# A change to a kernel

A Trainium2 kernel in raw Bass. Each change is traced through the code before it is run; then its result is given, and at the end why.

## The inputs

The reference program's inputs, by name, type and shape:

~~~text
L0_attn_x: float32 [1, 2048, 128]
L0_attn_Wq: float32 [128, 128]
L0_attn_bq: float32 [128]
L0_attn_Wk: float32 [128, 128]
L0_attn_bk: float32 [128]
L0_attn_Wv: float32 [128, 128]
L0_attn_bv: float32 [128]
L0_attn_Wo: float32 [128, 128]
L0_attn_bo: float32 [128]
L0_ffn_router_w: float32 [16, 128]
L0_ffn_gate_up_proj: float32 [16, 128, 256]
L0_ffn_down_proj: float32 [16, 128, 128]
L0_ffn_shared_gate_w: float32 [512, 128]
L0_ffn_shared_up_w: float32 [512, 128]
L0_ffn_shared_down_w: float32 [128, 512]
L0_c: float32 [1, 128]
L0_wmod: float32 [128, 768]
L1_attn_Wk: float32 [128, 16]
L1_attn_Wv: float32 [128, 16]
L1_attn_Wq: float32 [8, 128, 16]
L1_attn_Wp: float32 [128, 128]
L1_attn_bp: float32 [128]
L1_ffn_W_r: float32 [128, 128]
L1_ffn_W_k: float32 [128, 128]
L1_ffn_W_v: float32 [128, 128]
L1_ffn_mu_r: float32 [128]
L1_ffn_mu_k: float32 [128]
L1_c: float32 [1, 128]
L1_wmod: float32 [128, 768]
~~~

## The kernel

This version passes the check below. Parts that the changes do not touch are left out, as marked.

~~~python
import concourse.bass as bass
from concourse import mybir
from contextlib import ExitStack
F32 = mybir.dt.float32
BF16 = mybir.dt.bfloat16
U32 = mybir.dt.uint32
I32 = mybir.dt.int32
ALU = mybir.AluOpType
ACT = mybir.ActivationFunctionType
AX = mybir.AxisListType
S = 2048
CH = 512
EPS = 1e-5
NEG = -1e30
LEAD = {(L, u): 5 if L == 0 or u == 7 else 4 if u > 4 else 3 for L, n in ((0, 16), (1, 8)) for u in range(n)}
MOST = (3, 5)
LAG = 1
STORED = (16 * 7, 16 * 5)
LOADED = {"k": 96, "q": 192, "k1": 48, "q1": 96}
PARTS = {("k", c): 2 for c in range(4)} | {("q", 0): 2}
PICKED = (("k", 0), ("q", 0))
PART_OF = {"k": (0, 1, 2, 0, 1, 0), "q": (0, 0, 0, 1, 1, 2)}
GROUPS = ((0, 12, 0, 28), (12, 16, 28, 20))
NT = 48
SLOTS = (16, 8)
UNITS = ([(c, q) for c in range(4) for q in range(4)], [(c, q) for c in range(4) for q in range(2)])
DCOLS = (8, 16)
QUADS = (4, 2)
STEPS0 = 256
PO = {n: i + 1 for i, n in enumerate(("ones", "k1", "mh", "id0", "id", "h0", "va", "idb", "mq0", "mq",
                                      "it0", "it1", "ub0", "xp0", "ub"))}
SCALED = {n: i + 1 for i, n in enumerate(("wo", "bo", "bp", "wp", "wvv", "dn"))}
def kts(L, u):
    return 16 if L == 0 else 4 * (UNITS[1][u][0] + 1)
def first_col(L, u, kt):
    return 0 if L == 0 else max(0, 128 * (kt - 4 * UNITS[1][u][0]))
def score_tiles(L, u):
    if L == 0:
        pairs = [(qt, kb) for kb in range(4) for qt in range(4)] if u == 0 else [(qt, kb) for qt in range(4) for kb in range(4)]
        return [(qt, pair, kb) for qt, kb in pairs for pair in range(2)]
    return [(qt, pair, kb) for qt in range(4) for kb in range(UNITS[1][u][0] + 1) for pair in range(2)]
class Plan:
    def __init__(self):
        self.order, self.turn, self.used, self.over, self.full, self.fills = [], {}, {}, {}, {}, {}
        self.slot, self.split_eng, self.xh_prev, self.pv = {}, {}, {}, {}
        self.wide, self.masks = set(), {}
        self.xb = self.pvs = self.s_next = self.t_next = self.tails = 0
        self.xh_key = [None, None]
        self.n_eng = {"dv": 0, "po": 0}
        self.gate = {}
    def stage(self, *a):
        self.order.append(a)
    def take(self, key, bank, over=(), filled=True):
        n = self.used.get(bank, 0)
        self.used[bank] = n + 1
        if filled:
            self.full[key] = self.fills[bank] = self.fills.get(bank, 0) + 1
        self.turn[key] = (bank, n)
        if over:
            self.over[key] = [(b, self.used.get(b, 0)) for b in over]
    def next_t(self):
        self.t_next += 1
        return f"T{(self.t_next - 1) % 3}"
    def norm(self, st, c):
        if st in (0, 3):
            self.xh_prev[st, c] = self.xh_key[c % 2]
        self.stage("norm", st, c)
    def turn_h(self, st, c, bank, over=()):
        self.take(("turn", st, c), bank, over)
        if st in (0, 3):
            self.xh_key[c % 2] = ("turn", st, c)
        self.stage("turn", st, c)
    def project(self, kind, c, bank, half=None):
        self.slot[kind, c] = len(self.slot)
        self.take((kind, c), bank)
        self.stage("project", kind, c, half)
    def split(self, kind, c, eng):
        self.n_eng[eng] += 1
        self.split_eng[kind, c] = (eng, self.n_eng[eng])
        self.stage("split", kind, c)
def make_plan():
    P = Plan()
    loads = []
    def load_slabs():
        while loads:
            kind, c = loads.pop(0)
            if (kind, c) not in PICKED:
                P.stage("load", kind, c, 0)
    def load_rest(*chunks):
        for kind, c in chunks:
            P.stage("load", kind, c, 1)
    def project(kind, c, bank):
        P.project(kind, c, bank)
    def split(kind, c, eng):
        P.split(kind, c, eng)
        loads.append((kind, c))
    later, after, light = {}, {}, {}
    ready = {}
    def at(step, *fns, book=later):
        for fn in fns:
            book.setdefault(step, []).append(fn)
    def at_side(step, *fns):
        at(step, *fns, book=light)
    def beside(key, *a):
        P.take((key,) + a, P.next_t())
        P.stage(key, *a)
    def next_s():
        P.s_next += 1
        return f"S{(P.s_next - 1) % 2}"
    def between(key, *a):
        b = next_s()
        P.take((key,) + a, b, (b + "a", b + "b"))
        if key in ("up", "m1"):
            P.gate[(key,) + a] = len(P.gate) + 1
        P.stage(key, *a)
    def project_q(c, half):
        if half == 0:
            P.project("q", c, P.next_t(), half)
        else:
            P.stage("project", "q", c, half)
            P.split("q", c, "po")
            at_side(16 * c + 2, lambda: P.stage("load", "q", c, 0))
    def scaled_weights():
        beside("bias_v")
        P.stage("scale")
        for c in range(4):
            P.xb += 1
            P.stage("bias0", c)
    def route(s, c, wait=3):
        at_side(s, lambda: P.stage("stats", 1, c))
        at_side(s + 0.5, lambda: P.norm(1, c))
        at(s + wait, lambda: P.turn_h(1, c, P.next_t()))
        at(s + wait + 1, lambda: beside("logits", c))
        at_side(s + wait + 1.5, lambda: P.stage("top", c))
        at_side(s + wait + 2, lambda: P.stage("prep", c))
    def sort(s, g):
        t0, t1 = GROUPS[g][:2]
        at(s, lambda: beside("rank", g))
        for i, t in enumerate((1, 1.5, 2, 2.5, 3, 4)):
            at_side(s + t, lambda i=i: P.stage("place", g, i))
        for k, t in enumerate(range(t0, t1)):
            at_side(s + 3 + k / 2, lambda t=t: P.stage("scatter", g, t))
        for k in range(SLOTS[g]):
            at_side(s + 4.5 + k * (0.5 if g else 0.75), lambda k=k: P.stage("fetch", g, k, P.pvs))
        s += 4 + (t1 - t0) // 2
        at_side(s, lambda: P.stage("sorted", g))
        return s + 2
    def experts(s, g, pace):
        n = GROUPS[g][3] // 2
        def m0(p):
            if p < n:
                beside("m0", g, p)
        def m1(p):
            if 0 <= p < n:
                between("m1", g, p)
        def m2(p):
            if 0 <= p < n:
                beside("m2", g, p)
                for k in (2 * p + SLOTS[g], 2 * p + 1 + SLOTS[g]):
                    if k < GROUPS[g][3]:
                        P.stage("fetch", g, k, P.pvs)
# ... lines 162 to 167 left out
    def shared(s, c, apart):
        for bl in range(4):
            at(s + apart * bl, lambda bl=bl: between("up", c, bl))
        at(s + 4 * apart, lambda: between("down", c))
    def setup1(s, c):
        def accept():
            P.stage("accept", c)
            P.stage("stats", 2, c)
        def turn():
            P.turn_h(2, c, P.next_t())
            P.xb += 1
            P.stage("bias1", c)
        def rows():
            for kind in ("q1", "k1"):
                project(kind, c, P.next_t())
            for kind in ("q1", "k1"):
                split(kind, c, "dv")
            load_slabs()
            ready[c] = now[0] + (4 if c == 3 else 3)
        def values():
            beside("v1", c)
            P.stage("v1_copy", c)
# ... lines 190 to 195 left out
    def mix(s, c):
        def turn():
            P.turn_h(3, c, P.next_t())
            at_side(now[0] + 1, lambda: P.stage("mix_x", c))
            at(now[0] + 2, lambda: beside("mix_k", c), lambda: beside("mix_r", c), book=after)
            at(now[0] + 4, lambda: beside("mix_v", c), book=after)
        at_side(s + 1, lambda: P.stage("stats", 3, c))
        at_side(s + 3, lambda: P.norm(3, c))
        at(s + 5, turn, book=after)
    def after_chunk(L, c, t):
# ... lines 206 to 209 left out
        elif c == 2:
# ... lines 211 to 213 left out
            s = experts(s, 0, 1)
            for i, wait in enumerate((0, 2, 5)):
                at_side(s + wait, lambda i=i: P.stage("gather", i))
            shared(s - 1, 1, 1)
# ... lines 218 to 246 left out
    for kind, pair, bank in (("k", 0, "S0a"), ("q", 0, "S0b"), ("k", 1, "S1b"), ("q", 1, "S1a")):
# ... lines 248 to 256 left out
    def values(c):
        P.take(("v", c), ("O", "T2")[c % 2])
        P.stage("values", c)
# ... lines 260 to 274 left out
    def may_begin(L, u):
        return L == 0 or ready.get(UNITS[1][u][0], now[0] + 1) <= now[0]
    def may_score():
        if si[0] >= len(tiles):
            return False
        return may_begin(*tiles[si[0]][:2])
    def emit_s():
        if not may_score():
            return
        t = tiles[si[0]]
        si[0] += 1
        L, u = t[:2]
        between("s", *t)
        if si[0] == len(tiles) or tiles[si[0]][:2] != (L, u):
            P.stage("neg", L, u)
            def neg_turn():
                P.take(("neg", L, u), P.next_t())
                P.stage("neg_turn", L, u)
                out[L, u] = 1
            urgent.append((now[0] + 2, neg_turn))
    def tail(d):
        banks = ("O", "T0", "O", "T1", "T0", "O") + ("S0a", "S1a", "T2", "S0b", "S1b", "T0", "T1", "O") * 4
        parts = ("os", "o_turn", "w_turn", "y", "norm", "turn", "mix_x", "mix_k", "mix_r", "mix_v")
        for j in range(4):
            if 0 <= d - j < len(parts):
                part = parts[d - j]
                if part not in ("os", "norm", "mix_x"):
                    b = banks[P.tails]
                    P.take(("tail", part, j), b, (b[:2],) if b[0] == "S" else ())
                    P.tails += 1
                P.stage("tail", part, j)
    def finish(L, u):
        c, quad = UNITS[L][u]
        last = quad == QUADS[L] - 1
        if (L, u) == units[-1]:
            for d in range(3, 13):
                tail(d)
            return
        P.stage("os", L, u)
        def o_turn():
            (between if L == 1 and u < 6 else beside)("o_turn", L, u)
            if last:
                at(now[0] + (2 if u < 15 else 1), w_turn)
        def w_turn():
            beside("w_turn", L, c)
            at(now[0] + 1, y)
        def y():
            P.take(("y", L, c), P.next_t())
            P.stage("y", L, c, P.xb)
            after_chunk(L, c, now[0])
        at(now[0] + 2, o_turn)
# ... lines 326 to 358 left out
    def do_light(half=0):
        for k in sorted(k for k in light if k <= now[0] + half):
            for fn in light.pop(k):
                fn()
    def do_later():
        if urgent and urgent[0][0] <= now[0]:
            urgent.pop(0)[1]()
            return
        for book in (later, after):
            k = min(book, default=now[0] + 1)
            if k <= now[0]:
                fn = book[k].pop(0)
                if not book[k]:
                    book.pop(k)
                fn()
                return
    def rate(L, J):
        k = 0
        for J2 in range(J, min(J + 24, len(steps))):
            due = sum(n for n, s0, of in zip(many, starts, units) if s0 - LEAD[of] <= J2 and may_begin(*of))
            k = max(k, -(-(due - si[0]) // (J2 - J + 1)))
        return min(k, MOST[L]) if may_score() else 0
# ... lines 381 to 395 left out
        elif i in (5, 7, 9, 11, 13, 15):
# ... lines 397 to 409 left out
        elif i in (25, 27, 29, 31):
# ... lines 411 to 419 left out
        L, u, _ = steps[min(J, len(steps) - 1)]
# ... lines 421 to 460 left out
    def __init__(self, engine, own):
        self.engine, self.own, self.n, self.met = engine, own, 0, {}
    def wait_ge(self, sem, value):
        if self.met.get(sem.name, 0) < value:
            self.engine.wait_ge(sem, value)
            self.met[sem.name] = value
    def tick(self, instruction):
        instruction.then_inc(self.own, 1)
        self.n += 1
    def settle(self):
        self.wait_ge(self.own, self.n)
def adaln_two_layers(nc, A, out):
    ctx = ExitStack()
    P = make_plan()
    order, turn = P.order, P.turn
    with ctx:
        def sb(name, shape, dt=F32):
            return ctx.enter_context(nc.sbuf_tensor(name, shape, dt))
        def pb(name, shape):
            return ctx.enter_context(nc.psum_tensor(name, shape, F32))
        def sem(name):
            return ctx.enter_context(nc.semaphore(name))
# ... lines 483 to 490 left out
        hT = sb("hT", [128, 1 + S])
        xh = sb("xh", [128, 8, 128])
        PT = [sb(f"PT{i}", [128, 1024]) for i in range(4)]
# ... lines 494 to 510 left out
        idf = sb("idf", [128, 128])
# ... lines 512 to 518 left out
        XP = sb("XP", [128, 16, 128])
        OH = sb("OH", [128, 16, 16])
        OHb = sb("OHb", [128, 16, 16], BF16)
        Ub = sb("Ub", [128, 128], BF16)
        onesb = sb("onesb", [128, 128], BF16)
        LT = sb("LT", [128, 16, 16])
        iti = sb("iti", [128, 33], I32)
        itf = sb("itf", [128, 33])
        k128 = sb("k128", [128, 16])
        posu = sb("posu", [128, 16], U32)
        idxu = sb("idxu", [128, NT], U32)
        sgT, suT = sb("sgT", [128, CH]), sb("suT", [128, CH])
        sdT = sb("sdT", [128, 4, 128])
        wk1, wv1 = sb("wk1", [128, 16]), sb("wv1", [128, 16])
        wq1 = sb("wq1", [128, 128])
        wp1 = sb("wp1", [128, 128])
        wr, wkk, wvv = (sb(n, [128, 128]) for n in ("wr", "wkk", "wvv"))
        mur, muk, omr, omk = (sb(n, [128, 1]) for n in ("mur", "muk", "omr", "omk"))
        desc = sb("desc", [128, 16])
        cc = sb("cc", [128, 2])
        csg = sb("csg", [128, 2])
        cs = sb("cs", [128, 2])
        mc = sb("mc", [128, 2, 4])
        gB = sb("gB", [128, 4, 128])
        gH = sb("gH", [128, 2, 128])
        rows = sb("rows", [128, 2, 128])
        half_score = sb("half_score", [128, 16])
        kv = sb("kv", [128, 584])
        rk = sb("rk", [128, 208])
        rt = sb("rt", [128, 12, 16])
        lg, eq, wv_ = (rt[:, 4 * i:4 * i + 4, :] for i in range(3))
        lm = sb("lm", [128, 16])
        wm = sb("wm", [128, 4])
        Sb = {r: pb(r, [128, 2, CH]) for r in ("S0", "S1")}
        BANK = {r: pb(r, [128, CH])[:, :] for r in ("T0", "T1", "T2", "O")}
# ... lines 554 to 556 left out
        sorted_x = [nc.dram_tensor(f"sorted_x{g}", [GROUPS[g][3] * 128, 128], F32).ap() for g in range(2)]
        sorted_y = [nc.dram_tensor(f"sorted_y{g}", [GROUPS[g][3] * 128, 128], F32).ap() for g in range(2)]
        scratch = {n: nc.dram_tensor(f"rows_{n}", [3, 16 if n == "k1" else 128, S], BF16).ap() for n in ("q", "k", "q1", "k1")}
# ... lines 560 to 565 left out
        XS = Vf[:, 0:3584].rearrange("p (i n) -> p i n", n=128)
# ... lines 567 to 571 left out
        mt = Kf[:, 0:20 * CH].bitcast(F32).rearrange("p (a n) -> p a n", n=CH)
# ... lines 573 to 576 left out
        F_SPLIT = {0: PT[0][:, 0:CH], 1: PT[0][:, CH:], 2: Os[:, 0, :]}
        def split_memory(kind, c):
            n = P.slot[kind, c]
            rows = 16 if kind == "k1" else 128
            if n < 3:
                return n, 0, F_SPLIT[n][0:rows], PT[1 + n][0:rows, 0:768].bitcast(BF16).rearrange("p (s n) -> p s n", s=3)
            first = 3 if n % 2 else 4
            return 3 + n % 2, (n - first) // 2, qf[0:rows, n % 2, :], q3[0:rows, n % 2, :, :]
# ... lines 585 to 587 left out
        po_const, dv_const, late_made = sem("po_const"), sem("dv_const"), sem("late_made")
# ... lines 589 to 595 left out
        low_parts = {"dv": sem("low_parts_dv"), "po": sem("low_parts_po")}
# ... lines 597 to 612 left out
        mix_x_act, mix_xk, mix_xr, mix_kk, mix_out, stored = (
            sem(n) for n in ("mix_x_act", "mix_xk", "mix_xr", "mix_kk", "mix_out", "stored"))
        xd = A["L0_attn_x"].rearrange("a (t p) n -> p (a t) n", p=128)
        off = lambda v: bass.IndirectOffsetOnAxis(ap=v, axis=0)
        def col(v):
            return v.rearrange("(n a) -> n a", a=1)
        def hc(c, a=0, b=CH):
            return hT[:, 1 + CH * c + a:1 + CH * c + b]
        def x_hat(s, t):
            return XP[:, t, :] if s in (1, 2) else xh[:, t % 8, :]
        def four(c):
            return slice(4 * c, 4 * c + 4)
        def global_unit(L, u):
            return u + 16 * L
        def step_no(L, j):
            return j + STEPS0 * L
        def shift_rows(L, u, h4):
            c, quad = UNITS[L][u]
            if L == 0:
                first = 64 * (h4 % 2) + 48
                return Qs[first:first + 3, 2 * quad + h4 // 2, CH * c:CH * c + CH]
            return Q1[96:99, 4 * quad + h4, CH * c:CH * c + CH]
        def tile(v, j):
            return v[:, 128 * j:128 * j + 128]
        def load_q(e, c, par, heads, loaded):
            cols = slice(CH * c, CH * c + CH)
            for j, part in enumerate((0, 0, 0, 1, 1, 2)):
                r0 = 64 * par + 8 * j
                src = scratch["q"][part, :, cols].rearrange("(d two h) n -> two d h n", two=2, h=8)[par]
                e.dma_start(Qs[r0:r0 + 8, heads, cols], src[:, heads, :]).then_inc(loaded, 16)
        def late_loads():
            return ((woT[:, :], A["L0_attn_Wo"]),
                    (boB[:, :], A["L0_attn_bo"].partition_broadcast(128)),
                    (bpB[:, :], A["L1_attn_bp"].partition_broadcast(128)),
                    (rwT[:, :], A["L0_ffn_router_w"]),
                    (sgT[:, :], A["L0_ffn_shared_gate_w"]), (suT[:, :], A["L0_ffn_shared_up_w"]),
                    (sdT[:, :, :], A["L0_ffn_shared_down_w"].rearrange("(b f) h -> f b h", f=128)),
                    (wk1[:, :], A["L1_attn_Wk"]), (wv1[:, :], A["L1_attn_Wv"]),
                    (wq1[:, :], A["L1_attn_Wq"].rearrange("c d q -> c (d q)")),
                    (wp1[:, :], A["L1_attn_Wp"]),
                    (wr[:, :], A["L1_ffn_W_r"]), (wkk[:, :], A["L1_ffn_W_k"]), (wvv[:, :], A["L1_ffn_W_v"]),
                    (mur[:, :], col(A["L1_ffn_mu_r"])), (muk[:, :], col(A["L1_ffn_mu_k"])))
        LD_W1 = 16 * 16
        def w_of(g, k):
            return Wt[g][k % SLOTS[g]]
        def two_before(g, p):
            return (g, p - 2) if p >= 2 else (0, GROUPS[0][3] // 2 - 2 + p) if g else None
        def two_tiles(v):
            return v.rearrange("p (k n) -> p k n", k=2)
        def pe_program(e):
            pe = Program(e, None)
            def opened(key):
                b, n = turn[key]
                pe.wait_ge(bank_free[b], n)
                for other, m in P.over.get(key, ()):
                    pe.wait_ge(bank_free[other], m)
                return BANK[b], bank_full[b]
            def done(key):
                b, n = turn[key]
                pe.wait_ge(bank_free[b], n + 1)
            def rows_in(c, quad, pair, kb):
                for kind, chunk in (("k", kb), ("q", c)):
                    if chunk == 0 and quad == 0:
                        done(("pick", kind, pair))
                    else:
                        pe.wait_ge(rows_loaded[kind, chunk, int(quad > 0 and (kind, chunk) in PARTS)], LOADED[kind])
            for name, *a in order:
# ... lines 680 to 786 left out
                elif name == "neg_turn":
                    L, u = a
                    U = global_unit(L, u)
# ... lines 790 to 796 left out
                elif name == "st":
# ... lines 798 to 805 left out
                    U = global_unit(L, u)
# ... lines 807 to 876 left out
                elif name == "tail" and ("tail",) + tuple(a) in turn:
                    part, j = a
                    bank, full = opened(("tail", part, j))
                    out_ = bank[:, 0:128]
                    if part == "o_turn":
                        done(("o_more", j) if j else ("o", 1, 7))
                        e.transpose(out_, tile(Os[:, 1, :], j), idf[:, :]).then_inc(full, 1)
                    elif part == "w_turn":
                        done(("tail", "o_turn", j))
                        e.transpose(out_, vw[:, 1, j, :], idf[:, :]).then_inc(full, 1)
                    elif part == "y":
                        done(("tail", "w_turn", j))
                        e.matmul(out_, tile(vwT[:, 1, :], j), wp1[:, :], start=True, stop=True).then_inc(full, 1)
                    elif part == "turn":
                        pe.wait_ge(ln_normed[3], 3 + j + 1)
                        e.transpose(out_, x_hat(3, 12 + j), idf[:, :]).then_inc(full, 1)
                    elif part == "mix_k":
                        pe.wait_ge(mix_xk, 3 + j + 1)
                        e.matmul(out_, wkk[:, :], tile(mt[:, 6, :], j), start=True, stop=True).then_inc(full, 1)
                    elif part == "mix_r":
                        pe.wait_ge(mix_xr, 3 + j + 1)
                        e.matmul(out_, tile(mt[:, 5, :], j), wr[:, :], start=True, stop=True).then_inc(full, 1)
                    else:
                        pe.wait_ge(mix_kk, 3 + j + 1)
                        e.matmul(out_, tile(mt[:, 7, :], j), wvv[:, :], start=True, stop=True).then_inc(full, 1)
                elif name == "logits":
                    (c,) = a
                    bank, full = opened(("logits", c))
                    done(("turn", 1, c))
                    pe.wait_ge(ld_w1, LD_W1)
                    for j in range(4):
                        m = e.matmul(bank[:, 16 * j:16 * j + 16], hc(c, 128 * j, 128 * j + 128), rwT[:, :], start=True, stop=True)
                    m.then_inc(full, 1)
                elif name == "up":
                    c, bl = a
                    done(("turn", 1, c))
                    pe.wait_ge(ld_w1, LD_W1)
                    _, full = opened(("up", c, bl))
                    two = Sb[turn["up", c, bl][0]]
                    e.matmul(two[:, 0, :], sgT[:, 128 * bl:128 * bl + 128], hc(c), start=True, stop=True).then_inc(gate_made, 1)
                    e.matmul(two[:, 1, :], suT[:, 128 * bl:128 * bl + 128], hc(c), start=True, stop=True).then_inc(full, 1)
                elif name == "down":
                    (c,) = a
# ... lines 920 to 970 left out
                elif name == "mix_k":
                    (c,) = a
                    bank, full = opened(("mix_k", c))
                    pe.wait_ge(mix_xk, c + 1)
                    e.matmul(bank[:, :], wkk[:, :], mt[:, 5 * (c % 2) + 1, :], start=True, stop=True).then_inc(full, 1)
                elif name == "mix_r":
                    (c,) = a
                    bank, full = opened(("mix_r", c))
                    pe.wait_ge(mix_xr, c + 1)
                    for j in range(4):
                        m = e.matmul(bank[:, 128 * j:128 * j + 128], mt[:, 5 * (c % 2), 128 * j:128 * j + 128], wr[:, :], start=True, stop=True)
# ... lines 982 to 990 left out
        def dv_program(e):
            dv = Program(e, dv_own)
            def filled(key):
                b, n = turn[key]
                dv.wait_ge(bank_full[b], P.full[key])
                return BANK[b], bank_free[b]
            def done(key):
                b, n = turn[key]
                dv.wait_ge(bank_free[b], n + 1)
            def passed(key):
                b, n = turn[key]
                dv.wait_ge(bank_full[b], P.full[key])
# ... lines 1003 to 1013 left out
            for name, *a in order:
# ... lines 1015 to 1064 left out
                elif name == "split":
                    kind, c = a
                    eng, k = P.split_eng[kind, c]
                    if eng == "dv":
# ... lines 1069 to 1073 left out
                        dv.settle()
                        e.tensor_tensor(parts[:, 2, :], f, parts[:, 1, :], ALU.subtract).then_inc(low_parts["dv"], 1)
                elif name == "pick" and a[0] == "q":
                    kind, pair = a
                    bank, free = filled(("pick", kind, pair))
                    e.tensor_copy(Qs[0:112, pair, 0:CH], bank[0:112, :]).then_inc(free, 1)
                elif name == "tail":
                    part, j = a
                    t = 12 + j
                    if part == "os" and j:
                        dv.wait_ge(pv_done, P.pv["tail", j])
                        if j == 1:
                            done(("o", 1, 7))
# ... lines 1087 to 1097 left out
                        e.tensor_tensor(vw[:, 1, j, 64:128].rearrange("p (g d) -> p g d", d=16), Mq[:, :, 0:16],
                                        rl[:, 1, 4 * j:4 * j + 4].unsqueeze(2).to_broadcast([128, 4, 16]), ALU.mult).then_inc(free, 1)
                    elif part == "y":
                        bank, free = filled(("tail", part, j))
                        dv.wait_ge(x_biased, P.xb)
                        e.tensor_tensor(xs[:, t, :], xs[:, t, :], bank[:, 0:128], ALU.add).then_inc(free, 1)
                        done(("tail", part, j))
                        dv.tick(e.bn_stats(st[:, t, :], xs[:, t, :]))
                        dv.settle()
                        e.bn_aggr(mv[:, t, :], st[:, t, :]).then_inc(ln_stats[3], 1)
                    elif part == "norm":
                        dv.wait_ge(ln_scale[3], 3 + j + 1)
                        if j == 0:
                            passed(("turn", 3, 1))
                        e.tensor_scalar(x_hat(3, t), xs[:, t, :], mv[:, t, 0:1], rs[:, t:t + 1], ALU.subtract, ALU.mult).then_inc(ln_normed[3], 1)
                    elif part == "mix_x":
                        hp = hT[:, CH * 3 + 128 * j:CH * 3 + 128 * j + 128]
                        for i, w, made in ((1, omk, mix_xk), (0, omr, mix_xr)):
                            dv.wait_ge(mix_x_act, 6 + 2 * j + 2 - i)
                            v = tile(mt[:, 5 + i, :], j)
                            e.scalar_tensor_tensor(v, hp, w[:, 0:1], v, ALU.mult, ALU.add).then_inc(made, 1)
                    elif part == "mix_v":
                        bank, free = filled(("tail", part, j))
                        done(("tail", "mix_r", j))
                        v = tile(mt[:, 9, :], j)
                        e.scalar_tensor_tensor(v, tile(mt[:, 8, :], j), 1.0, bank[:, 0:128], ALU.add, ALU.mult).then_inc(free, 1)
                        done(("tail", part, j))
                        e.tensor_tensor(xs[:, t, :], xs[:, t, :], v, ALU.add).then_inc(mix_out, 1)
                elif name == "s":
                    L, u, qt, pair, kb = a
                    _, free = filled(("s",) + tuple(a))
                    two = Sb[turn[("s",) + tuple(a)][0]]
                    n = CH if L == 0 or kb < UNITS[1][u][0] else 128 * (qt + 1)
                    h0 = 4 * qt + 2 * pair
                    e.tensor_reduce(mx[:, u % 2, h0:h0 + 2, kb], two[:, :, 0:n], AX.X, ALU.max).then_inc(free, 1)
                elif name == "neg":
# ... lines 1134 to 1136 left out
                    U = global_unit(L, u)
# ... lines 1138 to 1166 left out
                elif name == "top":
# ... lines 1168 to 1174 left out
                    dv.settle()
                    dv.wait_ge(late_made, 2)
                    dv.tick(e.tensor_tensor(wv_, eq, b4(desc[:, :].unsqueeze(1)), ALU.mult))
                    dv.settle()
# ... lines 1179 to 1292 left out
        def ac_program(e):
            ac = Program(e, None)
            def filled(key):
                b, n = turn[key]
                ac.wait_ge(bank_full[b], P.full[key])
                return BANK[b], bank_free[b]
            def done(key):
                b, n = turn[key]
                ac.wait_ge(bank_free[b], n + 1)
            def passed(key):
                b, n = turn[key]
                ac.wait_ge(bank_full[b], P.full[key])
            e.dma_start(cc[:, 0:1], A["L0_c"].rearrange("a n -> n a")).then_inc(ld_c, 16)
            e.dma_start(cc[:, 1:2], A["L1_c"].rearrange("a n -> n a")).then_inc(ld_c, 16)
            e.dma_start(wm_sb[0][:, 0:256], A["L0_wmod"][:, 0:256]).then_inc(ld_wa, 16)
            ups = []
            for name, *a in order:
                if name == "silu":
                    ac.wait_ge(ld_c, 32)
                    e.activation(csg[:, :], cc[:, :], ACT.Tanh, scale=0.5).then_inc(silu_half, 1)
                elif name == "turn":
                    s, c = a
                    bank, free = filled(("turn", s, c))
                    done(("mod", 0 if s == 0 else 1))
                    layer, k = s // 2, 2 * (s % 2)
                    e.activation(hc(c), bank, ACT.Identity, bias=mc[:, layer, k:k + 1], scale=mc[:, layer, k + 1:k + 2]).then_inc(free, 1)
                elif name == "project" and a[2] != 0:
                    kind, c, _ = a
                    bank, free = filled((kind, c))
                    slot, k, f, parts = split_memory(kind, c)
                    ac.wait_ge(rows_stored[slot], 16 * k)
                    n_rows = 16 if kind == "k1" else 128
                    if kind == "q":
                        ac.wait_ge(bq_scaled, 1)
                        e.activation(f, bank, ACT.Identity, bias=bqs[:, :], scale=8.0 ** -0.5).then_inc(free, 1)
                    elif kind == "k":
                        ac.wait_ge(ld_w0, 64)
                        e.activation(f, bank, ACT.Identity, bias=bk[:, :], scale=1.0).then_inc(free, 1)
                    else:
                        e.activation(f, bank[0:n_rows], ACT.Copy, scale=1.0 if kind == "k1" else 128.0 ** -0.5).then_inc(free, 1)
                    done((kind, c))
                    e.activation(parts[:, 0, :], f, ACT.Copy).then_inc(high_part, 1)
                elif name == "pick" and a[0] == "k":
                    kind, pair = a
                    bank, free = filled(("pick", kind, pair))
                    e.activation(Ks[0:112, pair, 0:CH], bank[0:112, :], ACT.Copy).then_inc(free, 1)
                elif name == "values":
                    (c,) = a
                    bank, free = filled(("v", c))
                    e.activation(Va[:, four(c), :, 0:8], bank.rearrange("p (t h d) -> p t h d", t=4, h=16), ACT.Copy).then_inc(free, 1)
                elif name == "gates":
                    bank, free = filled(("gates",))
                    e.activation(gf, bank, ACT.Copy).then_inc(free, 1)
                elif name == "bias_v":
                    bank, free = filled(("bias_v",))
                    e.activation(bvb[:, :], bank[:, 0:128], ACT.Copy).then_inc(free, 1)
                elif name == "rows":
                    bank, free = filled(("rows",))
                    e.activation(rows[:, 0, :], bank[:, 0:128], ACT.Copy)
                    e.activation(rows[:, 1, :], bank[:, 128:256], ACT.Copy, bias=1.0).then_inc(free, 1)
                elif name == "neg_turn":
                    L, u = a
                    bank, free = filled(("neg", L, u))
                    U = global_unit(L, u)
                    if U >= 2:
                        ac.wait_ge(shift_in[(U - 2) % 4], 64 * ((U - 2) // 4 + 1))
                    e.activation(nrow[:, U % 2, :], bank.bitcast(BF16)[0:12, 0:CH], ACT.Copy).then_inc(free, 1)
                elif name == "st":
                    L, j, u, kt, pair = a
                    J = step_no(L, j)
                    lo = first_col(L, u, kt)
                    if (L, j, pair) in P.wide:
                        _, free = filled(("st", L, j, 2 * pair))
                        ac.wait_ge(pv_done, J - 1)
                        both = PT[(2 * j + pair) % 4][:, :].rearrange("p (i n) -> p i n", i=2)[:, :, lo:CH]
                        e.activation(both, Sb[turn["st", L, j, 2 * pair][0]][:, :, lo:CH], ACT.Exp).then_inc(free, 1)
                        continue
                    for i in range(2):
                        bank, free = filled(("st", L, j, 2 * pair + i))
                        if J >= 2:
                            ac.wait_ge(pv_done, J - 1)
                        e.activation(PT[(2 * j + pair) % 4][:, CH * i + lo:CH * i + CH], bank[:, lo:CH], ACT.Exp).then_inc(free, 1)
                elif name == "tail":
                    part, j = a
                    if part == "os" and j == 0:
                        ac.wait_ge(pv_done, P.pv["tail", 0])
                        passed(("o_turn", 1, 5))
                        e.activation(Os[:, 1, :], Ob, ACT.Copy).then_inc(bank_free["O"], 1)
                    elif part == "w_turn":
                        bank, free = filled(("tail", part, j))
                        passed(("y", 1, 1))
                        e.activation(tile(vwT[:, 1, :], j), bank[:, 0:128], ACT.Copy).then_inc(free, 1)
                    elif part == "turn":
                        bank, free = filled(("tail", part, j))
                        e.activation(hc(3, 128 * j, 128 * j + 128), bank[:, 0:128], ACT.Identity, bias=mc[:, 1, 2:3], scale=mc[:, 1, 3:4]).then_inc(free, 1)
                    elif part == "mix_x":
                        done(("tail", "turn", j))
                        done(("mix_v", 1))
                        ac.wait_ge(mix_out, 2)
                        e.activation(tile(mt[:, 6, :], j), hc(3, 128 * j, 128 * j + 128), ACT.Copy, scale=muk[:, 0:1]).then_inc(mix_x_act, 1)
                        e.activation(tile(mt[:, 5, :], j), hc(3, 128 * j, 128 * j + 128), ACT.Copy, scale=mur[:, 0:1]).then_inc(mix_x_act, 1)
                    elif part == "mix_k":
                        bank, free = filled(("tail", part, j))
                        v = tile(mt[:, 7, :], j)
                        e.activation(v, bank[:, 0:128], ACT.Relu).then_inc(free, 1)
                        done(("tail", part, j))
                        e.activation(v, v, ACT.Square).then_inc(mix_kk, 1)
                    elif part == "mix_r":
                        bank, free = filled(("tail", part, j))
                        e.activation(tile(mt[:, 8, :], j), bank[:, 0:128], ACT.Tanh, scale=0.5).then_inc(free, 1)
                elif name == "os":
                    L, u = a
                    U = global_unit(L, u)
                    ac.wait_ge(pv_done, P.pv[L, u])
                    if U >= 2:
                        passed(("o_turn",) + (((0, U - 2) if U - 2 < 16 else (1, U - 18))))
                    e.activation(Os[:, u % 2, :], Ob, ACT.Copy).then_inc(bank_free["O"], 1)
                elif name == "w_turn":
                    L, c = a
# ... lines 1412 to 1414 left out
                    elif L == 1:
                        passed(("y", 0, c + 2))
                    e.activation(vwT[:, c % 2, :], bank, ACT.Copy).then_inc(free, 1)
                elif name == "o_turn":
                    L, u = a
                    if L == 0:
                        bank, free = filled(("o_turn", L, u))
                        if u >= 2:
                            ac.wait_ge(vw_made, u - 1)
                        e.activation(om[:, u % 2, :, :], bank.rearrange("p (x w) -> p x w", w=32)[:, :, 0:9], ACT.Copy).then_inc(free, 1)
                elif name == "y":
                    L, c, _ = a
                    if L == 0:
                        bank, free = filled(("y", L, c))
                        e.activation(vw[:, c % 2, :, :].rearrange("p q n -> p (q n)"), bank, ACT.Copy).then_inc(free, 1)
                elif name == "logits":
                    (c,) = a
                    bank, free = filled(("logits", c))
                    if c:
                        ac.wait_ge(one_hot, c)
                    e.activation(lg, bank[:, 0:64].rearrange("p (t n) -> p t n", t=4), ACT.Copy).then_inc(free, 1)
                elif name == "prep":
                    (c,) = a
                    ac.wait_ge(one_hot, c + 1)
                    e.activation(half_score[:, four(c)], lm[:, four(c)], ACT.Tanh, scale=0.5).then_inc(score, 1)
                elif name == "rank":
                    (g,) = a
                    bank, free = filled(("rank", g))
                    if g:
                        ac.wait_ge(expert_rows, g)
                    e.activation(rk[:, :], bank[:, 0:208], ACT.Copy).then_inc(free, 1)
                elif name == "up":
                    c, bl = a
                    ac.wait_ge(gate_made, P.gate["up", c, bl])
                    if ups:
                        done(("up",) + ups[-1])
                    ups.append((c, bl))
                    e.activation(bsg, Sb[turn["up", c, bl][0]][:, 0, :], ACT.Tanh, scale=0.5).then_inc(gate_tanh, 1)
                elif name == "m0":
                    g, p = a
                    bank, free = filled(("m0", g, p))
                    if two_before(g, p):
                        passed(("m1",) + two_before(g, p))
                    e.activation(hS[p % 2], bank[:, 0:256], ACT.Copy).then_inc(free, 1)
                elif name == "m1":
                    g, p = a
                    ac.wait_ge(gate_made, P.gate["m1", g, p])
                    if two_before(g, p):
                        done(("m1",) + two_before(g, p))
                    e.activation(tS[p % 2], Sb[turn["m1", g, p][0]][:, 0, 0:256], ACT.Tanh, scale=0.5).then_inc(gate_tanh, 1)
                elif name == "m2":
                    g, p = a
                    bank, free = filled(("m2", g, p))
                    e.activation(XS[:, 2 * p:2 * p + 2, :], two_tiles(bank[:, 0:256]), ACT.Copy, scale=0.5).then_inc(free, 1)
                elif name == "mix_x":
                    (c,) = a
# ... lines 1471 to 1474 left out
                    if c >= 2:
                        done(("mix_v", c - 2))
                        ac.wait_ge(mix_out, c - 1)
                    ac.wait_ge(late_made, 4)
                    ac.wait_ge(po_const, PO["h0"])
# ... lines 1480 to 1490 left out
        def po_program(e):
            po = Program(e, po_own)
            def done(key):
                b, n = turn[key]
                po.wait_ge(bank_free[b], n + 1)
            def passed(key):
                b, n = turn[key]
                po.wait_ge(bank_full[b], P.full[key])
# ... lines 1499 to 1502 left out
            e.memset(mh[:, :], -0.5).then_inc(po_const, 1)
            e.memset(idf[:, :], 0.0).then_inc(po_const, 1)
            po.wait_ge(po_const, PO["id0"])
            e.affine_select(out=idf[:, :], in_=idf[:, :], compare_op=ALU.not_equal, fill=1.0, base=0, pattern=[[-1, 128]],
                            channel_multiplier=1).then_inc(po_const, 1)
            e.memset(hT[:, 0:1], 0.0).then_inc(po_const, 1)
            e.memset(Va[:, :, :, 8:9], 1.0).then_inc(po_const, 1)
            for name, *a in order:
# ... lines 1511 to 1518 left out
                elif name == "split":
                    kind, c = a
                    eng, k = P.split_eng[kind, c]
                    if eng == "po":
# ... lines 1523 to 1527 left out
                        po.settle()
                        e.tensor_tensor(parts[:, 2, :], f, parts[:, 1, :], ALU.subtract).then_inc(low_parts["po"], 1)
                elif name == "st" and (a[0], a[1], a[4]) in P.masks:
                    L, j, u, kt, pair = a
# ... lines 1532 to 1544 left out
                elif name == "constants":
                    po.wait_ge(po_const, PO["id"])
                    e.tensor_copy(idb[:, :], idf[:, :]).then_inc(po_const, 1)
                elif name == "late_pool":
                    e.memset(mq[:, :], 0.0).then_inc(po_const, 1)
# ... lines 1550 to 1561 left out
                elif name == "late_constants":
                    e.memset(V1[:, :, :], 1.0).then_inc(late_made, 1)
                    for n in range(16):
                        m = e.memset(desc[:, n:n + 1], float(16 - n))
                    m.then_inc(late_made, 1)
                    po.wait_ge(po_const, PO["ub"])
                    po.tick(e.memset(LT[:, :, :], 1.0))
                    e.tensor_copy(itf[:, :], iti[:, :]).then_inc(late_made, 1)
                    po.wait_ge(late_made, 3)
                    e.tensor_scalar(k128[:, :], itf[:, 0:16], 128.0, None, ALU.mult)
                    po.settle()
                    e.affine_select(out=LT[:, :, :], in_=LT[:, :, :], compare_op=ALU.is_gt, fill=0.0, base=0, pattern=[[1, 16], [-1, 16]],
                                    channel_multiplier=0)
                    po.wait_ge(ld_w1, LD_W1)
                    e.tensor_scalar(omr[:, :], mur[:, :], -1.0, 1.0, ALU.mult, ALU.add)
                    e.tensor_scalar(omk[:, :], muk[:, :], -1.0, 1.0, ALU.mult, ALU.add).then_inc(late_made, 1)
                elif name == "broadcast":
                    po.wait_ge(silu_done, 1)
                    po.wait_ge(dv_const, 1)
                    for l in range(2):
                        m = e.tensor_scalar(cb[:, l, :], onesf[:, :], cs[:, l:l + 1], None, ALU.mult)
                    m.then_inc(cb_made, 1)
                    po.wait_ge(ld_v, 32)
                    e.tensor_scalar(bvb[:, :], onesf[:, :], bv[:, 0:1], None, ALU.mult).then_inc(bv_made, 1)
                elif name == "gate_values":
                    done(("gates",))
                    sign, size = gt[:, 0:CH], gt[:, CH:]
                    po.tick(e.tensor_scalar(sign, gf, 0.0, 2.0, ALU.is_ge, ALU.mult))
                    po.settle()
                    po.tick(e.tensor_scalar(sign, sign, -1.0, None, ALU.add))
                    po.settle()
# ... lines 1593 to 1620 left out
                elif name == "neg":
                    L, u = a
                    po.wait_ge(neg_max, global_unit(L, u) + 1)
                    U = global_unit(L, u)
# ... lines 1625 to 1702 left out
        def sp_program(e):
            sp = Program(e, None)
            def done(key):
                b, n = turn[key]
                sp.wait_ge(bank_free[b], n + 1)
            def passed(key):
                b, n = turn[key]
                sp.wait_ge(bank_full[b], P.full[key])
# ... lines 1711 to 1719 left out
            for name, *a in order:
# ... lines 1721 to 1765 left out
                elif name == "neg_turn":
                    L, u = a
                    U = global_unit(L, u)
# ... lines 1769 to 1806 left out
        def _(e):
            sp_program(e)
        @block.tensor
        def _(e):
            pe_program(e)
        @block.vector
        def _(e):
            dv_program(e)
        @block.scalar
        def _(e):
            ac_program(e)
        @block.gpsimd
        def _(e):
            po_program(e)
_TURNED = ('L0_attn_Wq', 'L0_attn_Wk', 'L0_attn_Wv', 'L0_attn_Wo', 'L0_ffn_router_w', 'L0_ffn_shared_gate_w',
           'L0_ffn_shared_up_w', 'L0_ffn_shared_down_w', 'L1_ffn_W_r', 'L1_ffn_W_k', 'L1_ffn_W_v')
def kernel(**inputs):
# ... lines 1824 to 1832 left out
    for name in given:
# ... lines 1834 to 1840 left out
        args[name] = nc.dram_tensor(f"in_{name}", a.shape, _mybir.dt.from_np(a.dtype), kind="ExternalInput").ap()
    o = nc.dram_tensor("out_0", (1, 2048, 128), _mybir.dt.float32, kind="ExternalOutput").ap()
# ... lines 1843 to 1846 left out
~~~

## The check

Each version is built for the chip and then run in the instruction-level simulator with its race detector on. The run must end, and the outputs must be finite and agree with the reference within bounds. A version can fail by a data race, a semaphore race, a deadlock, NaN or inf, wrong values, a read of memory that it has not written, or a refusal by the build. The simulator fills memory that was never written with NaN and refuses most reads of bytes that still belong to an earlier tile. The race detector takes semaphore waits and drains, with what follows from them, as order. Queue order serves between TensorE's matmuls and transposes, except in the row-tile case below; on another engine it does not order a compute instruction's write after an earlier compute instruction's read, whatever the distance. It also counts as data races, when nothing orders them, two engines on one PSUM bank and 32-partition quadrant, reads included; two matmuls from different row tiles of one tiling mode into one bank and quadrant; and two Pool instructions in which different Q7 cores both read or both write the same 16 partitions, the cores being counted from each operand's start partition. A wait on an engine's compute instruction covers its earlier compute instructions. Most reads of SBUF or PSUM bytes last written under another tensor's name are refused, padding included.

## Change 1, to the kernel above

~~~diff
--- before.py
+++ after.py
@@ -294,11 +294,11 @@
             urgent.append((now[0] + 2, neg_turn))
     def tail(d):
         banks = ("O", "T0", "O", "T1", "T0", "O") + ("S0a", "S1a", "T2", "S0b", "S1b", "T0", "T1", "O") * 4
-        parts = ("os", "o_turn", "w_turn", "y", "norm", "turn", "mix_x", "mix_k", "mix_r", "mix_v")
+        parts = ("os", "o_turn", "w_turn", "y", "norm", "turn", "mix_k", "mix_r", "mix_v")
         for j in range(4):
             if 0 <= d - j < len(parts):
                 part = parts[d - j]
-                if part not in ("os", "norm", "mix_x"):
+                if part not in ("os", "norm"):
                     b = banks[P.tails]
                     P.take(("tail", part, j), b, (b[:2],) if b[0] == "S" else ())
                     P.tails += 1
@@ -307,7 +307,7 @@
         c, quad = UNITS[L][u]
         last = quad == QUADS[L] - 1
         if (L, u) == units[-1]:
-            for d in range(3, 13):
+            for d in range(3, 12):
                 tail(d)
             return
         P.stage("os", L, u)
@@ -535,6 +535,7 @@
         wr, wkk, wvv = (sb(n, [128, 128]) for n in ("wr", "wkk", "wvv"))
         mur, muk, omr, omk = (sb(n, [128, 1]) for n in ("mur", "muk", "omr", "omk"))
         desc = sb("desc", [128, 16])
+        mm = sb("mm", [128, 4])
         cc = sb("cc", [128, 2])
         csg = sb("csg", [128, 2])
         cs = sb("cs", [128, 2])
@@ -889,12 +890,13 @@
                         e.matmul(out_, tile(vwT[:, 1, :], j), wp1[:, :], start=True, stop=True).then_inc(full, 1)
                     elif part == "turn":
                         pe.wait_ge(ln_normed[3], 3 + j + 1)
-                        e.transpose(out_, x_hat(3, 12 + j), idf[:, :]).then_inc(full, 1)
+                        e.transpose(bank[:, 1:129], x_hat(3, 12 + j), idf[:, :])
+                        e.matmul(bank[:, 0:1], x_hat(3, 11 + j), idf[:, 127:128], start=True, stop=True).then_inc(full, 1)
                     elif part == "mix_k":
                         pe.wait_ge(mix_xk, 3 + j + 1)
                         e.matmul(out_, wkk[:, :], tile(mt[:, 6, :], j), start=True, stop=True).then_inc(full, 1)
                     elif part == "mix_r":
-                        pe.wait_ge(mix_xr, 3 + j + 1)
+                        done(("tail", "turn", j))
                         e.matmul(out_, tile(mt[:, 5, :], j), wr[:, :], start=True, stop=True).then_inc(full, 1)
                     else:
                         pe.wait_ge(mix_kk, 3 + j + 1)
@@ -1110,12 +1112,12 @@
                         if j == 0:
                             passed(("turn", 3, 1))
                         e.tensor_scalar(x_hat(3, t), xs[:, t, :], mv[:, t, 0:1], rs[:, t:t + 1], ALU.subtract, ALU.mult).then_inc(ln_normed[3], 1)
-                    elif part == "mix_x":
-                        hp = hT[:, CH * 3 + 128 * j:CH * 3 + 128 * j + 128]
-                        for i, w, made in ((1, omk, mix_xk), (0, omr, mix_xr)):
-                            dv.wait_ge(mix_x_act, 6 + 2 * j + 2 - i)
+                    elif part == "turn":
+                        bank, free = filled(("tail", part, j))
+                        dv.wait_ge(mix_x_act, 6 + 2 * j + 2)
+                        for i, share, made in ((1, 2, mix_xk), (0, 3, free)):
                             v = tile(mt[:, 5 + i, :], j)
-                            e.scalar_tensor_tensor(v, hp, w[:, 0:1], v, ALU.mult, ALU.add).then_inc(made, 1)
+                            e.scalar_tensor_tensor(v, bank[:, 0:128], mm[:, share:share + 1], v, ALU.mult, ALU.add).then_inc(made, 1)
                     elif part == "mix_v":
                         bank, free = filled(("tail", part, j))
                         done(("tail", "mix_r", j))
@@ -1383,14 +1385,13 @@
                         passed(("y", 1, 1))
                         e.activation(tile(vwT[:, 1, :], j), bank[:, 0:128], ACT.Copy).then_inc(free, 1)
                     elif part == "turn":
-                        bank, free = filled(("tail", part, j))
-                        e.activation(hc(3, 128 * j, 128 * j + 128), bank[:, 0:128], ACT.Identity, bias=mc[:, 1, 2:3], scale=mc[:, 1, 3:4]).then_inc(free, 1)
-                    elif part == "mix_x":
-                        done(("tail", "turn", j))
+                        bank, _ = filled(("tail", part, j))
                         done(("mix_v", 1))
                         ac.wait_ge(mix_out, 2)
-                        e.activation(tile(mt[:, 6, :], j), hc(3, 128 * j, 128 * j + 128), ACT.Copy, scale=muk[:, 0:1]).then_inc(mix_x_act, 1)
-                        e.activation(tile(mt[:, 5, :], j), hc(3, 128 * j, 128 * j + 128), ACT.Copy, scale=mur[:, 0:1]).then_inc(mix_x_act, 1)
+                        ac.wait_ge(late_made, 4)
+                        for i in range(2):
+                            e.activation(tile(mt[:, 6 - i, :], j), bank[:, 1:129], ACT.Identity, bias=mc[:, 1, 2:3],
+                                         scale=mm[:, i:i + 1]).then_inc(mix_x_act, 1)
                     elif part == "mix_k":
                         bank, free = filled(("tail", part, j))
                         v = tile(mt[:, 7, :], j)
@@ -1574,7 +1575,12 @@
                                     channel_multiplier=0)
                     po.wait_ge(ld_w1, LD_W1)
                     e.tensor_scalar(omr[:, :], mur[:, :], -1.0, 1.0, ALU.mult, ALU.add)
-                    e.tensor_scalar(omk[:, :], muk[:, :], -1.0, 1.0, ALU.mult, ALU.add).then_inc(late_made, 1)
+                    po.tick(e.tensor_scalar(omk[:, :], muk[:, :], -1.0, 1.0, ALU.mult, ALU.add))
+                    po.settle()
+                    done(("mod", 1))
+                    for i, share in enumerate((muk, mur, omk, omr)):
+                        m = e.tensor_tensor(mm[:, i:i + 1], share[:, :], mc[:, 1, 3:4], ALU.mult)
+                    m.then_inc(late_made, 1)
                 elif name == "broadcast":
                     po.wait_ge(silu_done, 1)
                     po.wait_ge(dv_const, 1)
~~~

### Trace

1. The hunks in order.
- `parts` loses "mix_x", so the tail has nine parts. The bank exclusion list becomes ("os", "norm").
- `finish` runs d = 3..11.
- New SBUF tensor `mm` [128, 4] F32, 16 bytes per partition.
- PE "turn" transposes into `bank[:, 1:129]`, plus a one-column matmul of `x_hat(3, 11 + j)` into `bank[:, 0:1]`.
- PE "mix_r" waits for bank_free of the turn bank instead of `mix_xr`.
- DV replaces its "mix_x" with a "turn" part that reads the bank and `mm[:, 2:4]`, writes mt 6 and 5, and increments `mix_xk` and `free`.
- ACT "turn" writes mt 6 and 5 from the bank and no longer writes `hc(3)`.
- Pool fills `mm` after waiting for `("mod", 1)`. The fourth `late_made` increment moves to the end of that.

2. Trip count. The indices are os 0, o_turn 1, w_turn 2, y 3, norm 4, turn 5, mix_k 6, mix_r 7, mix_v 8. The last part is j = 3 at d = 11, and `range(3, 12)` ends there. Tails 0 to 2 are staged in omitted lines and reach only indices 0 to 2, which are unchanged.

3. Banks, in take order.
- d=1: o_turn0 O. d=2: w_turn0 T0, o_turn1 O. d=3: y0 T1, w_turn1 T0, o_turn2 O.
- d=4: y1 S0a, w_turn2 S1a, o_turn3 T2. d=5: turn0 S0b, y2 S1b, w_turn3 T0.
- d=6: mix_k0 T1, turn1 O, y3 S0a. d=7: mix_r0 S1a, mix_k1 T2, turn2 S0b.
- d=8: mix_v0 S1b, mix_r1 T0, mix_k2 T1, turn3 O. d=9: mix_v1 S0a, mix_r2 S1a, mix_k3 T2.
- d=10: mix_v2 S0b, mix_r3 S1b. d=11: mix_v3 T0.

That is 28 takes from a list of 62. Every reuse follows a user from an earlier d, and `opened` waits for its free count. One increment per take remains: the turn bank's comes from DV's second instruction only, since ACT now discards `free`.

4. Can the tail's engines wait in a circle? For j = 0, DV norm0 (d=4) raises `ln_normed[3]` to 4, then PE turn0, then ACT's two activations, then DV turn0 after `mix_x_act` reaches 8, then PE mix_k0 on `mix_xk` 4 at d=6. For j = 1, ACT turn1 sits behind ACT mix_k0, which needs PE mix_k0, which needs DV turn0. All of those are earlier in their queues. For j = 3, turn3 at d=8 needs norm3 at d=7. No cycle appears. The count is 6 from three chunks, plus two per j: 8, 10, 12, 14, as DV asks.

5. PSUM sharing. The Trainium skill's PSUM page makes two engines on one bank and quadrant a collision, reads included. ACT and DV both read the turn bank now. DV runs only after `dv.wait_ge(mix_x_act, 6 + 2 * j + 2)`, which counts both ACT reads. ACT starts after bank_full, raised by the later PE instruction. PE's next use needs DV's free. Ordered.

6. Does the one-column matmul damage the transpose? `start=True` clears flags over the bank, not data, per the same page, and nothing accumulates there. The transpose writes columns 1 to 128 at 4-byte alignment, the matmul column 0. Its value is x_hat.T times column 127 of the identity, which is the last token of tile 11 + j. So `bank[:, 0:128]` holds the features shifted back by one token. PE completes matmuls in order, so the increment on the second covers the first.

7. Is `x_hat(3, 11)` alive at j = 0? It is `xh[:, 3, :]`. Chunk 2 (tiles 8 to 11) writes slots 0 to 3 in norm(3, 2). The tail norms write slots 4 to 7. `ln_normed[3] >= 4` includes the three chunk increments. For j = 1..3 the extra operand is slots 4, 5, 6, made by the previous tail norm and covered by the count. No printed later write reaches slot 3. Fine.

8. Arithmetic. ACT gives mt6 = muk·s·x + b and mt5 = mur·s·x + b, with s in `mc[:, 1, 3:4]` and b in `mc[:, 1, 2:3]`. DV adds omk·s·xprev (share 2) to mt6 and omr·s·xprev (share 3) to mt5. The old result was mu(sx+b) + (1-mu)(s·xprev+b), in which b has total weight 1. Equal apart from rounding. The tuple order (muk, mur, omk, omr) matches the indices 0, 1, 2, 3.

9. Is the unwritten `hc(3)` still read? The tail "mix_x" branches that read it are removed. Chunk 2's mixing uses columns up to chunk 2. Other readers of chunk 3 columns belong to earlier stages. Closed on the printed lines.

10. Waits lost or moved. mix_xr now stops at 3, and the printed non-tail waiter asks at most c + 1 = 3. PE mix_r reads mt5 after the turn bank's free, and that free is on the instruction that writes mt5. The old contents of mt 5..6 (chunk 1) are protected by `done(("mix_v", 1))` and `mix_out` 2 in the ACT branch. The stage moved from d=6 to d=5 within one contiguous run of `finish`, so no chunk work lies between.

11. Pool's `mm`. omr and omk are written, the tick is on omk, and `po.settle()` waits for it; that wait covers omr, and all operands span the same 128 partitions. muk and mur follow `ld_w1`. s follows `done(("mod", 1))`, the same condition ACT's ordinary "turn" uses for layer 1. The operands are SBUF, legal for Pool. late_made still totals 4, and waiters for 2 and 3 are met by the earlier increments. ACT now waits for `late_made` 4 in the tail, and DV inherits `mm` through `mix_x_act`. ACT reads omk nowhere; DV's chunk readers are behind late_made 4 through ACT.

12. Could Pool's new wait deadlock? That needs mod 1 to depend on Pool work staged after "late_constants". The stage positions are in omitted lines. The printed facts are that mod 1 is needed by the first route's turn, that "broadcast" supplies `cb`, and that late_constants already waits for `PO["ub"]` and all sixteen late loads. No printed line shows a cycle, but none excludes it completely.

13. Operand rules. DV's `scalar_tensor_tensor` has one PSUM input and one SBUF input, within the limit of one PSUM tensor. Its fp32 scalar is [128, 1]. ACT takes pointer bias and scale, both fp32. The matmul has K = 128, M = 128, N = 1 in one bank. All are legal.

14. Weighing. Counts, algebra, bank order and lifetimes close. The riskiest new access is DV's read of a bank that ACT also reads, closed by `dv.wait_ge(mix_x_act, 6 + 2 * j + 2)`. The residual risk is Pool's wait on mod 1, with its stage order unprinted. The forecast is a pass.

Verdict before the run: it passes the check (chance of passing: 84 in 100).

### Result

The version passed the check. It also gave the right result on a Trainium2 chip.

## Why change 1 passed

A near version failed with a data race:

~~~text
PsumBankConflict: PSUM bank conflict (core 0): DVE READ(S0) and the earlier Activation READ(S0) both use PSUM bank 1, partitions 0-31, and nothing orders them: the earlier instruction is Activation instruction #1563 and engine DVE is only synchronized with Activation instructions through #1562.
Prior Instruction I-15124 : ACT Activation out=[dt.float32@Ks_set+2560:[[8192, 128], [1, 128]]] in=[dt.float32@S0_set+513:[[1024, 128], [1, 128]], dt.float32@mc_set+6:[[8, 128], [1, 1]], dt.float32@mm_set+1:[[4, 128], [1, 1]], 0] func=ActivationFunctionType.Identity  update:S[mix_x_act]++1
[cut]
~~~

From that version to this one:

~~~diff
--- before.py
+++ after.py
@@ -1115,6 +1115,6 @@
                     elif part == "turn":
                         bank, free = filled(("tail", part, j))
+                        dv.wait_ge(mix_x_act, 6 + 2 * j + 2)
                         for i, share, made in ((1, 2, mix_xk), (0, 3, free)):
-                            dv.wait_ge(mix_x_act, 6 + 2 * j + 2 - i)
                             v = tile(mt[:, 5 + i, :], j)
                             e.scalar_tensor_tensor(v, bank[:, 0:128], mm[:, share:share + 1], v, ALU.mult, ALU.add).then_inc(made, 1)
~~~

The weakest point is the tail's "turn" bank, which both ACT and DVE now read. ACT's two activations read `bank[:, 1:129]` and write `mt` 6, then `mt` 5, each adding one to `mix_x_act`. DVE then reads `bank[:, 0:128]` twice. The skill's PSUM page decides the case: two engines on one bank and quadrant collide, reads included.

`dv.wait_ge(mix_x_act, 6 + 2 * j + 2)`, placed before DVE's loop, covers both activations; for j = 0 it asks for 8.

The near version waited inside the loop for `6 + 2 * j + 2 - i`. With i = 1 and j = 0 that is 7, which covers only the first activation. That orders the `mt` 6 data, but not the second ACT read of the bank. The message names that read: its output `Ks_set+2560` is `mt` 5 at j = 0 (5 × 512), its scale is `mm_set+1`, and its input `S0_set+513` is column 1 of S0b, reported as bank 1. ACT was covered through #1562 and #1563 was open.

In the kernel before the change the staggered wait was harmless: DVE read `hT` in SBUF, and only ACT read the turn bank. PE's reuse is held by `free` on DVE's second instruction. That later reuse cannot overlap ACT either, since DVE has waited for both ACT reads.

The trace in hindsight. The forecast was right. Step 5 decided it: it found both readers of the bank and the wait for both ACT reads, the very line the near version lacks.

Step 3 is false in "28 takes from a list of 62": the list holds 6 + 8 × 4 = 38 entries. The 28 takes and their banks recount correctly, so nothing runs out.

Steps 2, 9 and 12 leaned on left-out lines: the earlier tail calls, other readers of chunk 3 columns, and where Pool's `done(("mod", 1))` stands in the order. The passing run settles the open doubt of step 12, since no deadlock occurred. The correct result on the chip agrees.

To carry over. When a second engine begins to read a PSUM bank directly, check that its first access waits for every read of that bank by the other engine, not just for the instruction that made its SBUF operand.
